# A change to a kernel

A Trainium2 kernel in raw Bass. Each change is traced through the code before it is run; then its result is given, and at the end why.

## The kernel

This version passes the check below. Parts that the changes do not touch are left out, as marked.

~~~python
from contextlib import ExitStack
import concourse.bass as bass
from concourse import mybir
F32 = mybir.dt.float32
F32R = mybir.dt.float32r
BF16 = mybir.dt.bfloat16
I32 = mybir.dt.int32
ALU = mybir.AluOpType
ACT = mybir.ActivationFunctionType
AX = mybir.AxisListType
P = 128
LN_EPS = 1e-5
# ... lines 13 to 15 left out
U = 20
KRING = U // 2
HOTS = U // 2
# ... lines 19 to 25 left out
        self.N, self.D = x.shape
# ... lines 27 to 31 left out
        self.KD = self.D // P
# ... lines 33 to 35 left out
        self.NP = self.NB + self.NB % 2
# ... lines 37 to 50 left out
    def __init__(self, eng, sem, start=0):
        self.eng, self.sem, self.n = eng, sem, start
# ... lines 53 to 58 left out
def gps_layer(nc, x, src, dst, W_qkv, b_qkv, W_out, b_out, Wq, bq, Wk, bk, Wv, bv, Wfc, bfc,
# ... lines 60 to 62 left out
    with top:
# ... lines 64 to 68 left out
        t = {
            "ident": keep("ident", [P, P]),
            "ident16": keep("ident16", [P, P], BF16),
# ... lines 72 to 79 left out
        t["x1"] = keep("x1", [P, z.NP + 1, z.D])
        t["stats2"] = keep("stats2", [P, z.NP, 6])
        with ExitStack() as first:
# ... lines 83 to 97 left out
            t["gram"] = sb("gram", [P, z.KD, z.D + 1])
            with ExitStack() as qs:
# ... lines 100 to 105 stand in the diff
                score_stage(nc, z, t, k_tab, v_tab, x_buf)
            sb, _, sem = allocators(nc, first)
# ... lines 108 to 115 left out
def project_stage(nc, z, t, x, src, dst, W_qkv, b_qkv, W_out, b_out, Wq, bq, Wk, bk, Wv, bv, Wfc, bfc,
                  k_tab):
    N, D, H, KD, NB, NP, NT, E = z.N, z.D, z.H, z.KD, z.NB, z.NP, z.NT, z.E
# ... lines 119 to 124 left out
    XT = ceil_div(NB - 1, XPARTS)
    with ExitStack() as st:
# ... lines 127 to 143 stand in the diff
        pack_rows = sb("pack_rows", [P, z.TG, P])
        dstT = sb("dstT", [P, TW])
# ... lines 146 to 162 left out
        inside = sb("inside", [P, z.SPAD])
        wk = sb("wk", [P, KD, D])
# ... lines 165 to 173 stand in the diff
        cleared, eyes, consts, selectors = sem("cleared"), sem("eyes"), sem("consts"), sem("selectors")
# ... lines 175 to 188 stand in the diff
                pool.memset(src_rows[:, :, :], 0).then_inc(cleared, 1)
                pool.memset(dst_rows[:, :, :], (1 << PACK_BITS) - 1).then_inc(cleared, 1)
                pool.memset(count[:, :], 0.0).then_inc(cleared, 1)
                for eye in (t["ident"], t["ident16"]):
                    pool.memset(eye[:, :], 0.0).then_inc(eyes, 1)
                pool.wait_ge(eyes, 2)
                for eye in (t["ident"], t["ident16"]):
# ... lines 196 to 199 left out
                pool.memset(xn[:, :, D:D + 2], 1.0).then_inc(consts, 1)
                pool.memset(t["ones"][:, :], 1.0).then_inc(consts, 1)
                pool.memset(zrow[:, :], 0.0).then_inc(consts, 1)
# ... lines 203 to 227 left out
                pool.tensor_scalar(var_eps[:, :], mv[:, :, 1], LN_EPS, None, ALU.add).then_inc(rooted, 1)
                pool.memset(minus_half[:, :], -0.5).then_inc(rooted, 1)
                pool.wait_ge(rooted, 2)
                pool.tensor_tensor(rstd[:, :], var_eps[:, :], minus_half[:, :], ALU.pow).then_inc(ln, 1)
                pool.sem_inc(q_split, 4)
                with pool.Fori(0, NP // 2) as i:
                    for j in range(2):
                        part = [t["q3"][:, bass.ds(i * (2 * 3 * D) + (3 * j + m) * D, D)] for m in range(3)]
                        pool.wait_ge(q_out, i * 4 + (2 * j + 2))
                        pool.sem_inc(passed, 1)
                        pool.tensor_tensor(q_rest[:, j, :], qf[:, j, :], part[0], ALU.subtract).then_inc(q_split, 1)
# ... lines 239 to 241 left out
                        pool.sem_inc(passed, 1)
                        pool.tensor_tensor(part[2], q_rest[:, j, :], part[1], ALU.subtract).then_inc(q_split, 1)
            @block.sync
            def _(sp):
# ... lines 246 to 260 left out
                with sp.Fori(0, NP // 2) as i:
                    for j in range(2):
# ... lines 263 to 266 left out
                        sp.sem_inc(k_free, 1)
            @block.scalar
            def _(act):
# ... lines 270 to 278 left out
                def copy_turned(tile, slot):
                    act.wait_ge(turned, tile + 1)
                    act.activation(xnT_now[:, slot, :, :], ps_T[:, slot, 0:KD * P].rearrange("p (k c) -> p k c", k=KD),
                                   ACT.Copy).then_inc(xnT_ready, 1)
                    act.activation(t["xnT"][:, :, bass.ds(tile * P, P)],
                                   ps_T[:, slot, 0:KD * P].rearrange("p (k c) -> p k c", k=KD),
                                   ACT.Copy).then_inc(xnT_ready, 1)
                act.sem_inc(xnT_ready, 1)
                for n, w_t in enumerate((t["wkT"], t["wvT"], t["wfcT"])):
                    act.wait_ge(w_turned, n + 1)
                    act.activation(w_t[:, :, :].rearrange("p k n -> p (k n)"), ps_qkv[:, 1, 1, :], ACT.Copy)\
                        .then_inc(w_copied, 1)
                act.wait_ge(consts, 2)
                for k in range(KD):
                    act.activation(t["bq_wide"][:, k, :], t["ones"][:, :], ACT.Copy, scale=bq_col[:, k:k + 1])\
                        .then_inc(w_copied, 1)
                copy_turned(0, 0)
                with act.Fori(0, NP // 2) as i:
                    for j in range(2):
                        tile = i * 2 + j
                        act.wait_ge(qkv_done, tile + 1)
                        copy_turned(tile + 1, (j + 1) % 2)
            @block.vector
            def _(dve):
                def normalise(tile, slot):
                    dve.tensor_scalar(xn[:, slot, 0:D], xt[:, bass.ds(tile, 1), :], mv[:, bass.ds(tile, 1), 0],
                                      rstd[:, bass.ds(tile, 1)], ALU.subtract, ALU.mult).then_inc(xn_ready, 1)
# ... lines 306 to 308 left out
                dve.scalar_tensor_tensor(out=pack_rows[:, :, :], in0=src_rows[:, :, :], scalar=float(1 << PACK_BITS),
                                         in1=dst_rows[:, :, :], op0=ALU.mult, op1=ALU.add).then_inc(tab_rows, 1)
# ... lines 311 to 322 left out
                for i in range(NP + 1):
                    dve.bn_aggr(mv[:, i, :], stats[:, i, :]).then_inc(ln, 1)
# ... lines 325 to 331 left out
                c.add(dve.tensor_tensor(pack_diff[:, LEFT:LEFT + TW - 1], packT[:, 0:TW - 1], packT[:, 1:TW],
                                        ALU.subtract))
# ... lines 334 to 349 left out
                c.add(dve.tensor_tensor(first_diag[:, :], first_step[:, :], t["ident"][:, 0:NP], ALU.mult))
# ... lines 351 to 357 left out
                dve.sem_inc(k_free, 2)
                dve.sem_inc(qkv_free, 3)
                base = c.n
                dve.wait_ge(w_in, 32)
# ... lines 362 to 368 stand in the diff
                                                 in1=pack_diff[:, bass.ds(LEFT - 1 - tile, z.SPAD)],
                                                 op0=ALU.is_ge, op1=ALU.mult).then_inc(tab, 1)
                        dve.wait_ge(tab, i * 4 + (base + 2 * j + 1))
                        dve.tensor_tensor(pack_step[:, :], pack_step[:, :], moved[:, :], ALU.add).then_inc(tab, 1)
                        dve.wait_ge(qkv_done, tile + 2)
                        dve.wait_ge(q_split, i * 6 + (3 * j + 1))
                        dve.wait_ge(k_free, tile + 1)
                        q16 = t["q3"][:, bass.ds(i * (2 * 3 * D) + 3 * j * D, D)]
                        for part, o, signal in ((0, qf[:, j, :], q_out), (0, q16, q_out),
                                                (1, k_out_sb[:, j, :], k_out)):
                            cols = slice(part * z.DH, (part + 1) * z.DH)
# ... lines 380 to 385 left out
                        dve.sem_inc(qkv_free, 1)
# ... lines 387 to 396 left out
                c.add(dve.scalar_tensor_tensor(out=t["dst_rel"][:, :], in0=win_f[:, :], scalar=-float(P),
                                               in1=dst_f[:, :], op0=ALU.mult, op1=ALU.add))
# ... lines 399 to 401 left out
                c.add(dve.scalar_tensor_tensor(out=inside[:, :], in0=t["dst_rel"][:, :], scalar=float(P),
                                               in1=inside[:, :], op0=ALU.is_lt, op1=ALU.mult))
                c.settle()
                c.add(dve.scalar_tensor_tensor(out=moved[:, :], in0=dst_f[:, :], scalar=1.0,
# ... lines 406 to 413 stand in the diff
                    pe.wait_ge(xn_ready, tile + 1)
                    for k in range(KD):
                        last = pe.transpose(ps_T[:, slot, k * P:(k + 1) * P], xn[:, slot, k * P:(k + 1) * P],
# ... lines 417 to 423 stand in the diff
                    for g in range(z.TG):
                        last = pe.transpose(ps_qkv[:, 0, r, g * P:(g + 1) * P], edge_rows[:, g, :], t["ident"][:, :])
                last.then_inc(tab_turned, 1)
                pe.wait_ge(mix_in, 16 * 11)
                for n, w_sb in enumerate((wk, wv, wfc)):
                    if n:
                        pe.wait_ge(w_copied, n)
# ... lines 431 to 434 left out
                    last.then_inc(w_turned, 1)
                pe.wait_ge(consts, 7 + P // z.DH)
                pe.wait_ge(tab, 3 + NB - 1)
                pe.matmul(ps_qkv[:, 1, 0, 0:NP], t["ones"][:, :], count[:, :], start=True, stop=True)\
                    .then_inc(tab_counted, 1)
# ... lines 440 to 458 stand in the diff
                            for k in range(KD):
                                qk_cols = wqkv[:, k, a * W3:(a + 1) * W3].rearrange(
                                    "p (h c) -> p h c", c=3 * z.DH)[:, :, 0:2 * z.DH]
                                last = pe.matmul(ps_qkv[:, j, a, 0:W2].rearrange("p (h c) -> p h c", c=2 * z.DH),
# ... lines 463 to 472 stand in the diff
    loops = ((0, NP // 2, True), (NP // 2, STEPS // U - NP // 2, False))
    assert NP // 2 < STEPS // U
    with ExitStack() as st:
        sb, ps, sem = allocators(nc, st)
        k_in = sb("k_in", [P, KRING, D])
        index = sb("index", [P, U], I32)
        hot = sb("hot", [P, HOTS, P], BF16)
        hotT = sb("hotT", [P, 4, P], BF16)
        prod = sb("prod", [P, 4, D])
# ... lines 482 to 488 stand in the diff
        staged, hot_ready, hot_turned, hotT_ready = (sem("staged"), sem("hot_ready"), sem("hot_turned"),
                                                     sem("hotT_ready"))
# ... lines 491 to 496 stand in the diff
            @block.sync
            def _(sp):
# ... lines 499 to 503 left out
                sp.sem_inc(v_free, 1)
                with sp.Fori(0, NP) as i:
                    sp.wait_ge(v_ready, i + 2)
                    sp.dma_start(v_tab[bass.ds(i * P, P), :], v_out[:, :]).then_inc(v_sent, 16)
                    sp.wait_ge(v_sent, i * 16 + 16)
                    sp.sem_inc(v_free, 1)
            @block.gpsimd
            def _(pool):
                pool.memset(zeros[:, :], 0.0).then_inc(zeroed, 1)
                with pool.Fori(0, STEPS // U) as i:
                    for j in range(U):
# ... lines 515 to 518 left out
                        pool.sem_inc(passed, 1)
                        pool.indirect_dma_start(k_in[:, r, :], None, k_tab,
                                                bass.IndirectOffsetOnAxis(ap=index[:, j:j + 1], axis=0))\
                            .then_inc(k_landed[r // 2], 16)
            @block.scalar
            def _(act):
                for first, count, with_v in loops:
                    at = first * U
                    with act.Fori(0, count) as i:
                        for j in range(U):
                            if with_v and j % HALF == 0:
                                tile = i * 2 + j // HALF
                                act.wait_ge(v_done, i * 2 + (j // HALF + 1))
# ... lines 532 to 539 stand in the diff
                    dve.tensor_scalar(hot[:, slot, :], t["lane"][:, :], t["dst_rel"][:, bass.ds(s, 1)], None,
                                      ALU.is_equal).then_inc(hot_ready, 1)
                def stage_indices(column, s):
                    dve.tensor_copy(index[:, column:column + HALF], t["src_step"][:, bass.ds(s, HALF)])\
                        .then_inc(staged, 1)
                stage_indices(0, 0)
                stage_indices(HALF, HALF)
                dve.sem_inc(dot_done, KRING)
                dve.sem_inc(score_done, 4)
                dve.sem_inc(v_ready, 1)
# ... lines 550 to 552 left out
                for first, count, with_v in loops:
                    at = first * U
                    with dve.Fori(0, count) as i:
                        for j in range(0, U, 2):
                            r, a = j % KRING, j % 4
                            dve.wait_ge(q_ready, i * U + (at + j + 2))
                            dve.wait_ge(k_landed[r // 2], i * 64 + (64 * first + 32 * (j // KRING + 1)))
                            dve.wait_ge(score_done, i * U + (at + j + 2))
                            dve.tensor_tensor(prod[:, a:a + 2, :], k_in[:, r:r + 2, :], ps_q[:, a:a + 2, :],
                                              ALU.mult).then_inc(dot_done, 2)
                            for m in range(2):
                                one_hot(i * U + (at + j + m + AHEAD), (j + m + AHEAD) % HOTS)
                            dve.wait_ge(dot_done, i * U + (at + j + 2 + KRING))
                            dve.tensor_reduce(t["scores"][:, bass.ds(i * U + (at + j), 2), :],
                                              prod[:, a:a + 2, :].rearrange("p a (h c) -> p a h c", h=H),
# ... lines 568 to 573 stand in the diff
                                dve.wait_ge(v_free, i * 2 + (m + 1))
                                dve.tensor_tensor(v_out[:, :].rearrange("p (h c) -> p h c", h=H),
                                                  ps_v[:, 0:D].rearrange("p (h c) -> p h c", h=H),
                                                  t["bqkv"][:, :].rearrange("p (h c) -> p h c", h=H)[:, :, 2 * z.DH:],
                                                  ALU.add).then_inc(v_ready, 1)
            @block.tensor
# ... lines 580 to 587 stand in the diff
                    at = first * U
# ... lines 589 to 596 stand in the diff
                                                 t["q3"][:, bass.ds(node_tile[j] * (3 * D) + m * D, D)],
                                                 start=(m == 0), stop=(m == 2))
                            last.then_inc(q_ready, 1)
                            if with_v and j % HALF == 3:
                                m = j // HALF
                                pe.wait_ge(x_copied, i * 2 + (m + 1))
                                pe.wait_ge(v_ready, i * 2 + (m + 1))
                                for k in range(KD):
                                    v_cols = t["wqkv"][:, k, :].rearrange("p (h c) -> p h c", h=H)[:, :, 2 * z.DH:]
# ... lines 606 to 611 stand in the diff
    return [eng.snap(r, min_val=0, max_val=highest) for r in regs]
def softmax_stage(nc, z, t, v_tab):
    H, CJ, SPAD, D, KD, N = z.H, z.CJ, z.SPAD, z.D, z.KD, z.N
# ... lines 615 to 619 left out
    with ExitStack() as st:
        sb, ps, sem = allocators(nc, st)
# ... lines 622 to 624 left out
        S = sb("S", [P, L])
# ... lines 626 to 648 left out
        gram, rows = t["gram"], t["mix_rows"]
        ps_in = ps("ps_in", [P, 4, 512])
        ps_small = ps("ps_small", [P, 2, 512])
        ps_mix = ps("ps_mix", [P, KD, 512])
# ... lines 653 to 658 left out
        with nc.Block() as block:
# ... lines 660 to 740 left out
            def _(act):
                for n in range(2 * NG):
                    act.wait_ge(turned_in, n + 1)
                    g = n % NG
                    act.activation((keyT if n < NG else S)[:, g * GJ * P:(g + 1) * GJ * P], ps_in[:, n % 4, :],
                                   ACT.Copy, scale=1.0 if n < NG else COEF).then_inc(copied_in, 1)
                act.wait_ge(v, 3)
                act.activation(pen[:, :], starts[:, :], ACT.Copy, scale=-BIG).then_inc(act_done, 1)
                act.wait_ge(mix_pe, 1)
                act.activation(s_row[:, :], ps_mix[0:1, 0, 0:D], ACT.Copy).then_inc(mix_act, 1)
                act.activation(k_sum[:, :], ps_mix[0:1, 1, 0:D], ACT.Copy).then_inc(mix_act, 1)
                act.wait_ge(mix_pe, 2)
                act.activation(gk[:, :, :], ps_mix[:, :, 0:D], ACT.Copy).then_inc(mix_act, 1)
                act.wait_ge(mix_pe, 3)
                for k in range(KD):
                    act.activation(vk[:, k, :], ps_mix[:, k, k * P:(k + 1) * P], ACT.Copy).then_inc(mix_act, 1)
                for step, o in ((4, rfc), (5, t["mix_rhs"])):
                    act.wait_ge(mix_pe, step)
                    act.activation(o[:, :, :], ps_mix[:, :, 0:D], ACT.Copy).then_inc(mix_act, 1)
                act.wait_ge(mix_pe, 6)
                act.activation(t["out_bias"][:, :], ps_mix[:, 0, 0:D], ACT.Copy).then_inc(mix_act, 1)
# ... lines 762 to 766 left out
            def _(dve):
# ... lines 768 to 795 left out
                dve.sem_inc(swept, 1)
# ... lines 797 to 818 left out
                dve.sem_inc(swept, 1)
# ... lines 820 to 834 left out
                for g in range(NG):
                    cols = slice(g * GJ * P, (g + 1) * GJ * P)
                    dve.tensor_tensor(S[:, cols], S[:, cols], fwd[:, cols], ALU.subtract).then_inc(shifted, 1)
# ... lines 838 to 847 left out
def message_stage(nc, z, t, v_tab):
    D, H = z.D, z.H
    W = D + H
    HALF = U // 2
    ZSPLIT = z.NP // 2
    with ExitStack() as st:
        sb, ps, sem = allocators(nc, st)
        v_in, index, v_landed = t["v_in"], t["index_v"], t["v_landed"]
        hot = sb("hot_v", [P, 4, P])
# ... lines 857 to 859 left out
        staged, hot_ready, v_used, exp_ready = sem("staged_v"), sem("hot_v_ready"), sem("v_used"), sem("exp_ready")
# ... lines 861 to 863 left out
        with nc.Block() as block:
            @block.gpsimd
            def _(pool):
                pool.memset(t["acc"][:, ZSPLIT:, :], 0.0).then_inc(acc_zero_pool, 1)
                with pool.Fori(0, z.STEPS // U - 1) as i:
                    for j in range(U):
                        if j % HALF == 0:
                            pool.wait_ge(v_used, i * U + (j + HALF))
                            pool.wait_ge(staged, i * 2 + (j // HALF + 1))
                            pool.sem_inc(passed, 1)
# ... lines 874 to 879 left out
            def _(act):
# ... lines 881 to 883 left out
                def distances(s, slot):
                    for m in range(2):
                        act.activation(far[:, slot + m, :], t["lane"][:, :], ACT.Abs, scale=-1.0,
                                       bias=t["dst_rel"][:, bass.ds(s + m, 1)]).then_inc(far_ready, 1)
# ... lines 888 to 903 left out
            def _(dve):
                def weight(s, r, slot):
                    dve.tensor_tensor(weighted[:, slot:slot + 2, 0:D].rearrange("p a (h c) -> p a h c", h=H),
                                      v_in[:, r:r + 2, :].rearrange("p a (h c) -> p a h c", h=H),
                                      t["scores"][:, bass.ds(s, 2), :].unsqueeze(3)
                                      .to_broadcast([P, 2, H, z.DH]), ALU.mult).then_inc(v_used, 2)
                dve.sem_inc(added, 4)
# ... lines 911 to 915 left out
                with dve.Fori(0, z.STEPS // U) as i:
                    node_tile = load_windows(dve, t["window"], i, z.NB - 1)
                    for j in range(0, U, 2):
# ... lines 919 to 921 left out
                        if j % HALF == HALF - 2:
                            a = j + 2 - HALF
                            dve.tensor_copy(index[:, a:a + HALF],
                                            t["src_step"][:, bass.ds(i * U + (U + a), HALF)]).then_inc(staged, 1)
# ... lines 926 to 932 left out
            def _(pe):
                pe.sem_inc(summed, 1)
# ... lines 935 to 943 left out
def sublayer_stage(nc, z, t):
    D, H, KD, NB, NP, NT, N = z.D, z.H, z.KD, z.NB, z.NP, z.NT, z.N
    with ExitStack() as st:
        sb, ps, sem = allocators(nc, st)
# ... lines 948 to 957 left out
        msg_ready, turned, copied, out_done, evac = (sem("msg_ready"), sem("turned2"), sem("copied2"),
                                                     sem("out_done"), sem("evac2"))
        with nc.Block() as block:
            @block.scalar
            def _(act):
                def copy_turned(tile, slot):
                    act.wait_ge(turned, tile + 1)
                    act.activation(msgT[:, slot, :, :], ps_T[:, slot, 0:KD * P].rearrange("p (k c) -> p k c", k=KD),
                                   ACT.Copy).then_inc(copied, 1)
                    act.activation(xT_now[:, slot, :, :], t["xnT"][:, :, bass.ds(tile * P, P)],
                                   ACT.Copy).then_inc(copied, 1)
# ... lines 969 to 972 left out
            def _(dve):
# ... lines 974 to 976 left out
                def finish(i, j):
# ... lines 978 to 981 left out
                    rows = t["x1"][:, bass.ds(tile, 1), :]
                    dve.tensor_tensor(rows, rows, part[:, j, :].unsqueeze(1), ALU.add).then_inc(evac, 1)
                    dve.wait_ge(evac, i * 4 + (2 * j + 6))
                    dve.sem_inc(passed, 1)
                    dve.bn_stats(t["stats2"][:, bass.ds(tile, 1), :], rows).then_inc(ln2, 1)
                dve.sem_inc(evac, 4)
                with dve.Fori(0, NP // 2) as i:
# ... lines 989 to 991 left out
            def _(pool):
                def message(tile, slot):
                    pool.tensor_tensor(msg[:, slot, :].rearrange("p (h c) -> p h c", h=H),
                                       t["acc"][:, bass.ds(tile, 1), 0:D].rearrange("p a (h c) -> p (a h) c", h=H),
                                       rden[:, bass.ds(tile, 1), :].rearrange("p a h -> p (a h)").unsqueeze(2)
                                       .to_broadcast([P, H, z.DH]), ALU.mult).then_inc(msg_ready, 1)
# ... lines 998 to 1000 left out
                with pool.Fori(0, NP // 2 - 1) as i:
                    for j in range(2):
                        tile = i * 2 + j
                        pool.wait_ge(turned, tile + 1)
                        pool.sem_inc(passed_msg, 1)
                        message(tile + 2, j)
            @block.tensor
            def _(pe):
                def turn(tile, slot):
# ... lines 1010 to 1013 left out
                    last.then_inc(turned, 1)
# ... lines 1015 to 1028 left out
                with pe.Fori(0, NP // 2 - 1) as i:
                    for j in range(2):
                        tile_sum(i, j, True)
                for j in range(2):
                    tile_sum(NP // 2 - 1, j, j == 0)
# ... lines 1034 to 1039 stand in the diff
    FAR = 1 << 20
    with ExitStack() as st:
        sb, ps, sem = allocators(nc, st)
        h = sb("h", [P, NP, D])
        hT = sb("hT", [P, 2, 2 * KD, P])
        mv = sb("mv2", [P, NP, 2])
        rstd = sb("rstd2", [P, NP])
        var_eps = sb("var_eps2", [P, NP])
        minus_half = sb("minus_half2", [P, NP])
# ... lines 1049 to 1099 left out
        ready, small_in, ln2, rooted = sem("ready"), sem("small_in"), sem("ln2_aggr"), sem("rooted2")
        h_ready, turned, hT_ready, logit_done, logit_out = (
            sem("h_ready"), sem("turned3"), sem("hT_ready"), sem("logit_done"), sem("logit_out"))
# ... lines 1103 to 1116 left out
        with nc.Block() as block:
            @block.sync
            def _(sp):
                def load_w1(e):
                    sp.dma_start(w1_raw[:, :, :],
                                 w1[bass.ds(e, 1), :, :].rearrange("a (k p) f -> p (a k) f", p=P)).then_inc(w1_in, 16)
                def load_w2(e):
                    sp.dma_start(w2_raw[:, :, :],
                                 w2[bass.ds(e, 1), :, :].rearrange("a (k p) d -> p (a k) d", p=P)).then_inc(w2_in, 16)
                def load_b2(e, slot):
                    sp.dma_start(b2_wide[:, slot, :],
                                 b2[bass.ds(e, 1), :].rearrange("a d -> (a d)").partition_broadcast(P))\
                        .then_inc(b2_in[slot], 16)
                def load_rows(e, slot):
                    sp.dma_start(xb[:, slot, :, :],
                                 x_buf[bass.ds(e * CAP_ROWS, CAP_ROWS), :].rearrange("(c p) d -> p c d", p=P))\
                        .then_inc(xb_in[slot], 16)
                def store_rows(e, slot):
                    sp.dma_start(y_buf[bass.ds(e * CAP_ROWS, CAP_ROWS), :].rearrange("(c p) d -> p c d", p=P),
# ... lines 1136 to 1149 left out
                with sp.Fori(0, X // 2 - 1) as i:
                    for j in range(2):
# ... lines 1152 to 1161 left out
                        sp.sem_inc(y_free, 1)
# ... lines 1163 to 1167 left out
                for g, (a, b) in enumerate(groups):
                    b = min(b, NB - 1)
                    sp.wait_ge(x2_ready, g + 1)
                    if b > a:
                        sp.dma_start(out[a * P:b * P, :].rearrange("(n p) d -> p n d", p=P), t["x1"][:, a:b, :])\
                            .then_inc(out_sent, 16)
                sp.dma_start(out[(NB - 1) * P:N, :], t["x1"][0:NT, NB - 1, :]).then_inc(out_sent, 16)
                sp.wait_ge(out_sent, 16 * (ceil_div(NB - 1, YT) + 1))
            @block.gpsimd
            def _(pool):
                pool.memset(minus_half[:, :], -0.5).then_inc(rooted, 1)
# ... lines 1179 to 1185 stand in the diff
                pool.memset(hid[:, :, CAP:CAP_ROWS], 0.0).then_inc(ready, 1)
                pool.iota(lane_less[:, :], [[1, X]], base=-X, channel_multiplier=0,
# ... lines 1188 to 1194 left out
                pool.tensor_tensor(w1_lo[:, :, :], w1_raw[:, :, :], w1_hi[:, :, :], ALU.subtract).then_inc(w1_split, 1)
                pool.wait_ge(route_done, 1)
                for n in range(NB):
                    pool.indirect_dma_start(x_buf, bass.IndirectOffsetOnAxis(ap=to_row[:, n:n + 1], axis=0),
                                            h[:, n, :], None, bounds_check=X * CAP_ROWS - 1,
                                            oob_is_err=False).then_inc(scattered, 16)
                def low_w2(highs):
                    pool.wait_ge(w2_hi_ready, highs)
                    pool.tensor_tensor(w2_lo[:, :, :], w2_raw[:, :, :], w2_hi[:, :, :], ALU.subtract)\
                        .then_inc(w2_split, 1)
                with pool.Fori(0, X - 1) as i:
                    low_w2(i * 2 + 2)
                    pool.wait_ge(w1_hi_ready, i * 2 + 4)
                    pool.tensor_tensor(w1_lo[:, :, :], w1_raw[:, :, :], w1_hi[:, :, :], ALU.subtract)\
# ... lines 1209 to 1213 left out
                for n in range(NB):
                    pool.indirect_dma_start(h[:, n, :], None, y_buf,
                                            bass.IndirectOffsetOnAxis(ap=from_row[:, n:n + 1], axis=0))\
                        .then_inc(y_back[n // YT], 16)
            @block.scalar
            def _(act):
                def high_w1(half):
                    act.activation(w1_hi[:, half, :], w1_raw[:, half, :], ACT.Copy).then_inc(w1_hi_ready, 1)
                def high_w2(half):
                    chunks = slice(half * FT // 2, (half + 1) * FT // 2)
                    act.activation(w2_hi[:, chunks, :], w2_raw[:, chunks, :], ACT.Copy).then_inc(w2_hi_ready, 1)
                act.wait_ge(b1_turned, 1)
                act.activation(b1T[:, :], ps_y[:, 0, 0:X * FT], ACT.Copy).then_inc(b1_ready, 1)
                for pair in range(NP // 2):
                    act.wait_ge(turned, pair + 1)
                    act.activation(hT[:, pair % 2, :, :], ps_T[:, pair % 2, :].rearrange("p (k c) -> p k c", c=P),
                                   ACT.Copy).then_inc(hT_ready, 1)
# ... lines 1231 to 1235 left out
                def copy_rows(turns):
                    act.wait_ge(xb_turned, turns)
                    for k in range(KD):
                        act.activation(xbT_hi[:, k, :], ps_T[:, k, :], ACT.Copy).then_inc(xbT_hi_ready, 1)
                def hidden(i, j, more):
                    for f in range(FT):
# ... lines 1242 to 1244 left out
                        act.activation(hid[:, f % 2, 0:CAP], ps_h[:, f % 2, 0:CAP], ACT.Relu,
                                       bias=b1T[:, bass.ds(i * (2 * FT) + (j * FT + f), 1)]).then_inc(hid_ready, 1)
# ... lines 1247 to 1257 left out
                with act.Fori(0, X // 2 - 1) as i:
# ... lines 1259 to 1262 left out
                for g, (a, b) in enumerate(groups):
                    act.wait_ge(y_back[g], 16 * (b - a))
                    for n in range(a, b):
                        act.activation(h[:, n, :], h[:, n, :], ACT.Copy, scale=weight[:, n:n + 1]).then_inc(y_scaled, 1)
            @block.vector
            def _(dve):
                dve.sem_inc(y_ready, 1)
                for n in range(NP):
                    dve.bn_aggr(mv[:, n, :], t["stats2"][:, n, :]).then_inc(ln2, 1)
# ... lines 1272 to 1280 stand in the diff
                    .then_inc(logit_out, 1)
                dve.wait_ge(logit_out, 1)
# ... lines 1283 to 1290 left out
                dve.tensor_tensor(logits[:, :, :], logits[:, :, :], wide(top[:, :]), ALU.subtract).then_inc(exps, 1)
# ... lines 1292 to 1296 left out
                run(dve.tensor_tensor(is_top[:, :, :], is_top[:, :, :],
                                      lane_less[:, :].unsqueeze(1).to_broadcast([P, NP, X]), ALU.mult))
# ... lines 1299 to 1308 left out
                run(dve.tensor_tensor(running[:, :, :], running[:, :, :], tile_total[:, :, :], ALU.subtract))
                run(dve.tensor_tensor(rank[:, :, :], running[:, :, :],
                                      ps_s[:, 0, 0:NP * X].rearrange("p (t e) -> p t e", e=X), ALU.add))
                run(dve.tensor_tensor(rank[:, :, :], rank[:, :, :], chosen[:, :, :], ALU.mult))
                run(dve.tensor_reduce(pos[:, :], rank[:, :, :], AX.X, ALU.add))
                run(dve.tensor_scalar(kept[:, :], pos[:, :], float(CAP), None, ALU.is_le))
                run(dve.tensor_tensor(weight[:, :], prob[:, :], kept[:, :], ALU.mult))
                run(dve.tensor_scalar(dropped[:, :], dropped[:, :], 0.0, None, ALU.is_ge))
                run(dve.tensor_tensor(dropped[:, :], dropped[:, :], kept[:, :], ALU.is_ge))
                run(dve.tensor_scalar(first_row[:, :], choice[:, :], float(X), float(CAP_ROWS), ALU.add, ALU.mult))
                run(dve.tensor_scalar(pos_c[:, :], pos[:, :], float(CAP), -1.0, ALU.min, ALU.add))
                run(dve.tensor_tensor(row_f[:, 0, :], first_row[:, :], pos_c[:, :], ALU.add))
                run(dve.scalar_tensor_tensor(out=row_f[:, 1, :], in0=dropped[:, :], scalar=float(FAR),
                                             in1=row_f[:, 0, :], op0=ALU.mult, op1=ALU.add))
                run(dve.tensor_copy(from_row[:, :], row_f[:, 0, :]))
                run(dve.tensor_copy(to_row[:, :], row_f[:, 1, :]))
                dve.sem_inc(route_done, 1)
                dve.sem_inc(y_free, 2)
                def split_rows(done):
                    for k in range(KD):
                        dve.wait_ge(xbT_hi_ready, done + k + 1)
                        dve.tensor_tensor(xbT_lo[:, k, :], ps_T[:, k, :], xbT_hi[:, k, :], ALU.subtract)\
                            .then_inc(xbT_lo_ready, 1)
                def expert(i, j, more):
                    for f in range(FT):
# ... lines 1334 to 1337 left out
                        dve.tensor_tensor(hid_lo[:, f, :], hid[:, f % 2, :], hid_hi[:, f, :],
                                          ALU.subtract).then_inc(hid_split, 1)
# ... lines 1340 to 1354 left out
                for g, (a, b) in enumerate(groups):
# ... lines 1356 to 1366 left out
                    dve.tensor_tensor(t["x1"][:, a:b, :], t["x1"][:, a:b, :], pos_part, ALU.add).then_inc(x2_ready, 1)
                    dve.wait_ge(x2_ready, g + 1)
            @block.tensor
            def _(pe):
                pe.wait_ge(small_in, 48)
                pe.transpose(ps_y[:, 0, 0:X * FT], b1_rows[:, :], t["ident"][0:X * FT, 0:X * FT]).then_inc(b1_turned, 1)
                def turn(pair):
                    for m in range(2):
                        pe.wait_ge(h_ready, pair * 2 + m + 1)
# ... lines 1376 to 1378 left out
                    last.then_inc(turned, 1)
# ... lines 1380 to 1429 left out
                pe.sem_inc(y_done, 1)
# ... lines 1431 to 1454 left out
~~~

## The check

Each version is built for the chip and then run in the instruction-level simulator with its race detector on. The run must end, and the outputs must be finite and agree with the reference within bounds. A version can fail by a data race, a semaphore race, a deadlock, NaN or inf, wrong values, a read of memory that it has not written, or a refusal by the build. The simulator fills memory that was never written with NaN and refuses most reads of bytes that still belong to an earlier tile.

## Change 1, to the kernel above

~~~diff
--- before.py
+++ after.py
@@ -100,6 +100,10 @@
                 sb, _, _ = allocators(nc, qs)
                 t["wqkv"] = sb("wqkv", [P, z.KD, 3 * z.D])
                 t["bqkv"] = sb("bqkv", [P, 3 * z.D])
+                t["xn"] = sb("xn", [P, 2, z.D + 2])
+                t["mv"] = sb("mv", [P, z.NP + 1, 2])
+                t["rstd"] = sb("rstd", [P, z.NP + 1])
+                t["zrow"] = sb("zrow", [1, 512])
                 t["q3"] = sb("q3", [P, z.NP * 3 * z.D], BF16)
                 project_stage(nc, z, t, x, src, dst, W_qkv, b_qkv, W_out, b_out, Wq, bq, Wk, bk, Wv, bv,
                               Wfc, bfc, k_tab)
@@ -127,17 +131,14 @@
         sb, ps, sem = allocators(nc, st)
         xt = t["x1"]
         stats = sb("stats", [P, NP + 1, 6])
-        mv = sb("mv", [P, NP + 1, 2])
-        rstd = sb("rstd", [P, NP + 1])
         var_eps = sb("var_eps", [P, NP + 1])
         minus_half = sb("minus_half", [P, NP + 1])
-        xn = sb("xn", [P, 2, D + 2])
+        xn, mv, rstd, zrow = t["xn"], t["mv"], t["rstd"], t["zrow"]
         xnT_now = sb("xnT_now", [P, 2, KD, P])
         wqkv, bqkv = t["wqkv"], t["bqkv"]
         qf = sb("qf", [P, 2, D])
         q_rest = sb("q_rest", [P, 2, D])
         k_out_sb = sb("k_out_sb", [P, 2, D])
-        zrow = sb("zrow", [1, 512])
         dst_rows = sb("dst_rows", [P, z.TG, P], I32)
         src_rows = sb("src_rows", [P, z.TG, P], I32)
         dst_rows_f = sb("dst_rows_f", [P, z.TG, P])
@@ -165,9 +166,7 @@
         wv = sb("wv", [P, KD, D])
         wfc = sb("wfc", [P, KD, D])
         bq_col = sb("bq_col", [P, KD])
-        gram = t["gram"]
         ps_T = ps("ps_T", [P, 2, 512])
-        ps_G = ps("ps_G", [P, KD, 512])
         ps_qkv = ps("ps_qkv", [P, 2, 2, 512])
         rooted = sem("rooted")
         passed = sem("passed")
@@ -175,14 +174,14 @@
         x_in = [sem(f"x_in{part}") for part in range(XPARTS + 1)]
         w_in, mix_in, edges_in = sem("w_in"), sem("mix_in"), sem("edges_in")
         ln, xn_ready, turned, xnT_ready = sem("ln"), sem("xn_ready"), sem("turned"), sem("xnT_ready")
-        gram_done, qkv_done, qkv_free = sem("gram_done"), sem("qkv_done"), sem("qkv_free")
+        qkv_done, qkv_free = sem("qkv_done"), sem("qkv_free")
         q_out, k_out = sem("q_out"), sem("k_out")
         q_split = sem("q_split")
         k_sent = [sem("k_sent0"), sem("k_sent1")]
         k_free = sem("k_free")
         tab, tab_rows, tab_turned, tab_counted = sem("tab"), sem("tab_rows"), sem("tab_turned"), sem("tab_counted")
         tab_started = sem("tab_started")
-        w_turned, w_copied, gram_out = sem("w_turned"), sem("w_copied"), sem("gram_out")
+        w_turned, w_copied = sem("w_turned"), sem("w_copied")
         with nc.Block() as block:
             @block.gpsimd
             def _(pool):
@@ -362,7 +361,7 @@
                 with dve.Fori(0, NP // 2) as i:
                     for j in range(2):
                         tile = i * 2 + j
-                        dve.wait_ge(gram_done, tile + 1)
+                        dve.wait_ge(turned, tile + 1)
                         normalise(tile + 1, (j + 1) % 2)
                         dve.scalar_tensor_tensor(out=moved[:, :], in0=step_no[:, :],
                                                  scalar=first_step[:, bass.ds(tile, 1)],
@@ -406,8 +405,6 @@
                                                in1=inside[:, :], op0=ALU.add, op1=ALU.mult))
                 c.settle()
                 c.add(dve.tensor_scalar(t["key"][:, :], moved[:, :], -1.0, None, ALU.add))
-                dve.wait_ge(gram_done, NP + 2)
-                dve.tensor_copy(gram[:, :, :], ps_G[:, :, 0:D + 1]).then_inc(gram_out, 1)
             @block.tensor
             def _(pe):
                 def turn(tile, slot):
@@ -417,7 +414,6 @@
                                             t["ident"][:, :])
                     last.then_inc(turned, 1)
                 pe.sem_inc(qkv_done, 1)
-                pe.sem_inc(gram_done, 1)
                 pe.wait_ge(eyes, 4)
                 pe.wait_ge(tab_rows, 1)
                 for r, edge_rows in enumerate((dst_rows_f, pack_rows)):
@@ -440,19 +436,12 @@
                 pe.wait_ge(tab_started, 1)
                 pe.matmul(ps_qkv[:, 1, 0, 0:z.SPAD], t["ones"][0:NP, :], started[0:NP, :], start=True, stop=True)\
                     .then_inc(tab_counted, 1)
-                for k in range(KD):
-                    pe.matmul(ps_G[:, k, 0:D + 2], zrow[:, 0:P], zrow[:, 0:D + 2], start=True, stop=False,
-                              skip_group_check=True)
                 turn(0, 0)
                 pe.wait_ge(w_copied, 3)
                 pe.wait_ge(w_in, 32)
                 with pe.Fori(0, NP // 2) as i:
                     for j in range(2):
                         tile = i * 2 + j
-                        for k in range(KD):
-                            last = pe.matmul(ps_G[:, k, 0:D + 2], xn[:, j, k * P:(k + 1) * P], xn[:, j, :],
-                                             start=False, stop=False, skip_group_check=True)
-                        last.then_inc(gram_done, 1)
                         pe.wait_ge(xnT_ready, tile * 2 + 2)
                         pe.wait_ge(qkv_free, tile + 2)
                         for a in range(2):
@@ -463,10 +452,6 @@
                                                  xnT_now[:, j, k, :], qk_cols, start=(k == 0), stop=(k == KD - 1))
                         last.then_inc(qkv_done, 1)
                         turn(tile + 1, (j + 1) % 2)
-                for k in range(KD):
-                    last = pe.matmul(ps_G[:, k, 0:D + 2], zrow[:, 0:P], zrow[:, 0:D + 2], start=False, stop=True,
-                                     skip_group_check=True)
-                last.then_inc(gram_done, 1)
 def score_stage(nc, z, t, k_tab, v_tab, x_buf):
     D, H, KD, NP, STEPS = z.D, z.H, z.KD, z.NP, z.STEPS
     HALF = U // 2
@@ -482,7 +467,9 @@
         zeros = sb("zeros", [P, CAP_ROWS // P * D])
         xT_v = sb("xT_v", [P, KD, P])
         v_out = sb("v_out", [P, D])
-        ps_hot = ps("ps_hot", [P, 4, 1024], BF16)
+        ps_hot = ps("ps_hot", [P, 2, 1024], BF16)
+        ps_G = ps("ps_G", [P, KD, 512])
+        xn = t["xn"]
         ps_q = ps("ps_q", [P, 4, D])
         ps_v = ps("ps_v", [P, 512])
         k_landed = [sem(f"k_landed{r}") for r in range(KRING // 2)]
@@ -491,6 +478,7 @@
         passed = sem("passed_k")
         q_ready, dot_done, score_done = sem("q_ready"), sem("dot_done"), sem("score_done")
         zeroed, padded, tail_zero = sem("zeroed"), sem("padded"), sem("tail_zero")
+        xn_ready, gram_done, gram_out = sem("xn_ready_v"), sem("gram_done"), sem("gram_out")
         x_copied, v_done, v_ready, v_sent, v_free = (sem("x_copied"), sem("v_done"), sem("v_ready"), sem("v_sent"),
                                                      sem("v_free"))
         with nc.Block() as block:
@@ -532,8 +520,11 @@
                                 act.activation(xT_v[:, :, :], t["xnT"][:, :, bass.ds(tile * P, P)],
                                                ACT.Copy).then_inc(x_copied, 1)
                             act.wait_ge(hot_turned, i * U + (at + j + 1))
-                            act.activation(hotT[:, j % 4, :], ps_hot[:, j % 4, 0:P], ACT.Copy)\
+                            act.activation(hotT[:, j % 4, :], ps_hot[:, j % 2, 0:P], ACT.Copy)\
                                 .then_inc(hotT_ready, 1)
+                    if with_v:
+                        act.wait_ge(gram_done, NP + 3)
+                        act.activation(t["gram"][:, :, :], ps_G[:, :, 0:D + 1], ACT.Copy).then_inc(gram_out, 1)
             @block.vector
             def _(dve):
                 def one_hot(s, slot):
@@ -568,6 +559,13 @@
                                               AX.X, ALU.add).then_inc(score_done, 2)
                             if j % HALF == HALF - 2:
                                 stage_indices(j + 2 - HALF, i * U + (at + U + j + 2 - HALF))
+                            if with_v and j % HALF == 0:
+                                m = j // HALF
+                                dve.wait_ge(gram_done, i * 2 + (m + 1))
+                                tile = i * 2 + m
+                                dve.tensor_scalar(xn[:, m, 0:D], t["x1"][:, bass.ds(tile, 1), :],
+                                                  t["mv"][:, bass.ds(tile, 1), 0], t["rstd"][:, bass.ds(tile, 1)],
+                                                  ALU.subtract, ALU.mult).then_inc(xn_ready, 1)
                             if with_v and j % HALF == HALF // 4 * 4:
                                 m = j // HALF
                                 dve.wait_ge(v_done, i * 2 + (m + 2))
@@ -580,8 +578,12 @@
             def _(pe):
                 def turn(s, j):
                     pe.wait_ge(hot_ready, s + 1)
-                    pe.transpose(ps_hot[:, j % 4, 0:P], hot[:, j % HOTS, :], t["ident16"][:, :]).then_inc(hot_turned, 1)
+                    pe.transpose(ps_hot[:, j % 2, 0:P], hot[:, j % HOTS, :], t["ident16"][:, :]).then_inc(hot_turned, 1)
                 pe.sem_inc(v_done, 1)
+                pe.sem_inc(gram_done, 2)
+                for k in range(KD):
+                    pe.matmul(ps_G[:, k, 0:D + 2], t["zrow"][:, 0:P], t["zrow"][:, 0:D + 2], start=True, stop=False,
+                              skip_group_check=True)
                 turn(0, 0)
                 turn(1, 1)
                 for first, count, with_v in loops:
@@ -589,8 +591,8 @@
                     with pe.Fori(0, count) as i:
                         node_tile = load_windows(pe, t["window"], i, z.NB - 1, at)
                         for j in range(U):
+                            pe.wait_ge(hotT_ready, i * U + (at + j + 1))
                             turn(i * U + (at + j + 2), (j + 2) % U)
-                            pe.wait_ge(hotT_ready, i * U + (at + j + 1))
                             pe.wait_ge(dot_done, i * U + (at + j + 1 + KRING - 4))
                             for m in range(3):
                                 last = pe.matmul(ps_q[:, j % 4, :], hotT[:, j % 4, :],
@@ -606,6 +608,18 @@
                                     last = pe.matmul(ps_v[:, 0:D].rearrange("p (h c) -> p h c", h=H), xT_v[:, k, :],
                                                      v_cols, start=(k == 0), stop=(k == KD - 1))
                                 last.then_inc(v_done, 1)
+                            if with_v and j % HALF == 7:
+                                m = j // HALF
+                                pe.wait_ge(xn_ready, i * 2 + (m + 1))
+                                for k in range(KD):
+                                    last = pe.matmul(ps_G[:, k, 0:D + 2], xn[:, m, k * P:(k + 1) * P], xn[:, m, :],
+                                                     start=False, stop=False, skip_group_check=True)
+                                last.then_inc(gram_done, 1)
+                    if with_v:
+                        for k in range(KD):
+                            last = pe.matmul(ps_G[:, k, 0:D + 2], t["zrow"][:, 0:P], t["zrow"][:, 0:D + 2],
+                                             start=False, stop=True, skip_group_check=True)
+                        last.then_inc(gram_done, 1)
 def load_windows(eng, window, i, highest, at=0):
     regs = [eng.alloc_register(f"window_{at}_{j}") for j in range(U)]
     eng.load(regs, window[0:1, bass.ds(i * U + at, U)])
@@ -1034,6 +1048,7 @@
 def expert_stage(nc, z, t, gate_w, gate_b, w1, b1, w2, b2, x_buf, y_buf, out):
     N, D, KD, NB, NP, NT, X, F, FT, CAP = z.N, z.D, z.KD, z.NB, z.NP, z.NT, z.X, z.F, z.FT, z.CAP
     CT = CAP_ROWS // P
+    FIRST = 4
     YT = 4
     groups = [(a, min(a + YT, NB)) for a in range(0, NB, YT)]
     CAPE = CAP + CAP % 2
@@ -1179,7 +1194,9 @@
                 pool.wait_ge(ln2, NP)
                 pool.tensor_scalar(var_eps[:, :], mv[:, :, 1], LN_EPS, None, ALU.add).then_inc(rooted, 1)
                 pool.wait_ge(rooted, 2)
-                pool.tensor_tensor(rstd[:, :], var_eps[:, :], minus_half[:, :], ALU.pow).then_inc(rooted, 1)
+                for tiles in (slice(0, FIRST), slice(FIRST, NP)):
+                    pool.tensor_tensor(rstd[:, tiles], var_eps[:, tiles], minus_half[:, tiles], ALU.pow)\
+                        .then_inc(rooted, 1)
                 pool.memset(upper16[:, :], 1.0).then_inc(ready, 1)
                 pool.memset(ones16[:, :], 1.0).then_inc(ready, 1)
                 pool.memset(zeros[:, :], 0.0).then_inc(ready, 1)
@@ -1272,9 +1289,11 @@
                 dve.wait_ge(ln2, NP)
                 dve.wait_ge(rooted, 3)
                 dve.wait_ge(small_in, 48)
-                with dve.Fori(0, NP) as i:
-                    dve.tensor_scalar(h[:, bass.ds(i, 1), :], t["x1"][:, bass.ds(i, 1), :], mv[:, bass.ds(i, 1), 0],
-                                      rstd[:, bass.ds(i, 1)], ALU.subtract, ALU.mult).then_inc(h_ready, 1)
+                for n in range(NP):
+                    if n == FIRST:
+                        dve.wait_ge(rooted, 4)
+                    dve.tensor_scalar(h[:, n, :], t["x1"][:, n, :], mv[:, n, 0:1], rstd[:, n:n + 1],
+                                      ALU.subtract, ALU.mult).then_inc(h_ready, 1)
                 dve.wait_ge(logit_done, 1)
                 dve.tensor_tensor(logits[:, :, :], ps_s[:, 0, 0:NP * X].rearrange("p (t e) -> p t e", e=X),
                                   gate_bias[:, :].unsqueeze(1).to_broadcast([P, NP, X]), ALU.add)\
~~~

### Trace

1. The hunks, in order.
- Lines 100: `xn`, `mv`, `rstd`, `zrow` move into the `qs` scope as `t[...]`.
- Lines 127: local allocations replaced by those names.
- Lines 165: `ps_G` and `gram` leave `project_stage`.
- Lines 175: semaphores `gram_done`, `gram_out` leave it.
- Line 362: DVE waits on `turned >= tile + 1` in place of `gram_done >= tile + 1` before `normalise`.
- Lines 406, 417, 440, 463: the gram copy, `pe.sem_inc(gram_done, 1)`, the opening, loop and closing `ps_G` matmuls are removed.
- Lines 482: `ps_hot` goes from 4 to 2 banks; `ps_G` (KD banks) joins `score_stage`.
- Lines 491: new `xn_ready_v`, `gram_done`, `gram_out`.
- Lines 532: ACT reads `ps_hot[:, j % 2]`; copies `ps_G` to `t["gram"]` after the first loop.
- Lines 568: DVE normalises `x1` into `xn[:, m]`.
- Lines 580, 589: PE writes `ps_hot[:, j % 2]`, presets `gram_done` by 2, opens `ps_G`, waits on `hotT_ready` before `turn`.
- Lines 606: gram matmuls at `j % HALF == 7`, closing matmuls.
- Lines 1034, 1179, 1272: `FIRST = 4`, split `rstd` power, unrolled normalisation.

2. PSUM space in `score_stage`. The old `project_stage` held `ps_T` 2 + `ps_G` KD + `ps_qkv` 4 banks, so KD is at most 2. The whole-bank view `ps_T[:, pair % 2, :]` into `hT[P, 2, 2 * KD, P]` gives 2·KD·128 = 512, so KD = 2 and D = 256. New total: `ps_hot` 2 × 2048 B = 4096, `ps_G` 4096, `ps_q` 4 × 1024 = 4096, `ps_v` 2048: 14336 of 16384 bytes. It fits. Every size is a multiple of 2048, so `ps_G` shares no bank with a neighbour. SBUF grows in `score_stage` by about 2064 B for `xn`, 2048 B for `zrow` and the small statistics; the total cannot be formed.

3. The changed wait in `project_stage`. Does `normalise(tile + 1, (j + 1) % 2)` overwrite a slot still being read? With the gram matmuls gone, the only printed reader of `xn` is `turn`. Tile 0: DVE writes slot 1 after `turned >= 1`; slot 1 has no earlier reader. Tile 1: DVE writes slot 0, last read by `turn(0, 0)`, which gives `turned` = 1; the wait asks 2. Tile 6: slot 1 was read by `turn(5)`, `turned` = 6, wait 7. Last, tile NP−1: wait NP, and `turned` reaches NP+1. `last.then_inc(turned, 1)` sits on the final transpose, and the Trainium skill ("TensorE: Matmul & The Clock Gate") states that matmuls start and end in program order, so it covers all KD transposes. No cycle through `turned`: `turn(tile)` needs `xn_ready >= tile + 1`, from `normalise(tile)`, whose own wait is `turned >= tile`.

4. Waits that left with the removed blocks. The loop gram matmuls carried no wait of their own. `dve.wait_ge(gram_done, NP + 2)` guarded only the copy. Is the PSUM of the stage still quiet at its end? The last PE instruction is now `turn(NP)`, and ACT's `copy_turned(NP)` waits `turned >= NP + 1`. `turn(tile + 1)` overwrites a `ps_T` slot read twice by `copy_turned(tile − 1)`: with the preset 1 those reads bring `xnT_ready` to 2·tile + 1, below PE's unchanged wait `tile * 2 + 2`. `gram_out` had no printed waiter.

5. The two-bank `ps_hot`. Step s = 0: PE waits `hotT_ready >= 1`, meaning ACT finished reading bank 0 for step 0, then `turn(2, 2)` writes bank 0. Step 1: wait 2, write bank 1. At j = 18, `(j + 2) % U` = 0, bank 0, matching `j % 2` since U = 20 is even. While PE writes bank s % 2, ACT may read step s+1 in the other bank; ACT's read of step s+2 waits `hot_turned >= s + 3`, given by that very transpose. Progress holds: copy s needs `hot_turned >= s + 1`, from `turn(s)` issued at step s−2. `hotT[:, j % 4]` reuse: copy s+4 needs `turn(s + 4)`, issued at step s+2 after the matmuls of step s, which by the order in step 3 have ended. That turn still follows those matmuls.

6. First reads under the new names. `t["zrow"]` and `xn[:, :, D:D + 2]` are set by the pool memsets in `project_stage`, through the aliases `zrow` and `xn`; `mv` by `bn_aggr`, `rstd` by the pool power, for NP+1 tiles. All outlive the stage in `qs`. `t["x1"]` is `xt`, still the raw input; the printed update to it comes in `sublayer_stage`. The operands repeat the form of `normalise`: SBUF in and out on DVE.

7. The `xn` ring in `score_stage`. `gram_done` is 2 after the preset and tile + 3 after the gram of a tile. DVE writes slot m for tile t after `gram_done >= t + 1`. Tiles 0, 1: waits 1, 2, met by the preset; the slots have no reader yet in this block. Tile 2: wait 3, the gram of tile 0, the last reader of slot 0. Tile NP−1: wait NP, the gram of tile NP−3, same slot. PE reads slot m after `xn_ready >= t + 1`, which counts from 0 with one increment per tile. Can a wait for 1 be met ambiguously by the jump to 2? The preset is one increment, issued on PE before any gram, and no gram increment can precede it or DVE's write.

8. Cycle between DVE and PE? DVE steps j = 0, 2, …; `j % 10 == 0` holds at 0 and 10. PE steps every j; 7 and 17 qualify. At j = 0 DVE has waited `q_ready >= 2` and then needs a gram from the previous trip. PE at j = 7 needs the normalise of DVE's j = 0, which, of this trip's PE steps, depends only on steps 0 and 1. At j = 10 DVE needs the gram of tile 2i−1, done at j = 17 of the previous trip. Every wait points backwards.

9. Accumulation and copy-out. The opening `start=True` matmuls write zeros over 128 partitions × 258 columns of each `ps_G` bank. The Trainium skill ("PSUM — Partial Sum Buffer") states that `first_mm` clears bits only in the bank holding the output, so the starts on `ps_q`, `ps_v` and the `ps_hot` transposes leave these banks alone (step 2). Tiles 0 to NP−1 are summed, as before. After NP grams `gram_done` = NP + 2; the closing matmuls give NP + 3, which is ACT's wait. No later PE write touches `ps_G`. ACT may read PSUM. PE issues the closing matmuls before its second loop without needing ACT: its last wait is `hotT_ready >= at`, from ACT's first loop. `turn(at)` and `turn(at + 1)` are already issued. The readers of `gram` are in a later block; those lines are left out.

10. `expert_stage`. `rooted`: memset 1, add 2, first power 3, second power 4. Could 3 come from the second power? The Trainium skill ("GPSIMD Engine Reference") states an instruction completes when all eight cores are done, each core taking its share of N before N+1, so value 3 follows the first power. DVE reads `rstd[:, 0:4]` after 3 and `rstd[:, 4:NP]` after `dve.wait_ge(rooted, 4)` at n = 4; the columns are disjoint. `mv[:, n, 0:1]` and `rstd[:, n:n + 1]` are both fp32 [P, 1]. `h_ready` still reaches NP. NP is not printed; `slice(FIRST, NP)` needs NP above 4. No printed line waits on `rooted` elsewhere.

11. Weighing. No certain fault was found. The riskiest new access is PE's transpose into `ps_hot[:, j % 2]` over a bank ACT just read, closed by the moved `pe.wait_ge(hotT_ready, i * U + (at + j + 1))`; next is the `xn` overwrite, closed by `dve.wait_ge(gram_done, i * 2 + (m + 1))`. Residual risk lies in SBUF space and left-out lines. The version is expected to pass.

Verdict before the run: it passes the check (chance of passing: 80 in 100).

### Result

The version passed the check.

## Why change 1 passed

A near version failed with a data race:

~~~text
PsumBankConflict: PSUM bank conflict (core 0): Activation READ(ps_hot) and the earlier PE WRITE(ps_hot) both use PSUM bank 0, partitions 0-31, and nothing orders them: the earlier instruction is PE instruction #184 and engine Activation is only synchronized with PE instructions through #183.
Prior Instruction I-1782 :  PE Matmult wait:S[hot_ready]>=2 out=[dt.bfloat16@ps_hot_set+512:[[2048, 128], [1, 128]]] in=[dt.bfloat16@ident16_set:[[128, 128], [1, 128]], dt.bfloat16@hot_set+128:[[1280, 128], [1, 128]]] start_tensor_calc=True stop_tensor_calc=True is_transpose=True tile_size=(128, 128) tile_position=(0, 0)  update:S[hot_turned]++1
[cut]
~~~

From that version to this one:

~~~diff
--- before.py
+++ after.py
@@ -468,5 +468,5 @@
         xT_v = sb("xT_v", [P, KD, P])
         v_out = sb("v_out", [P, D])
-        ps_hot = ps("ps_hot", [P, 4, 512], BF16)
+        ps_hot = ps("ps_hot", [P, 2, 1024], BF16)
         ps_G = ps("ps_G", [P, KD, 512])
         xn = t["xn"]
@@ -521,5 +521,5 @@
                                                ACT.Copy).then_inc(x_copied, 1)
                             act.wait_ge(hot_turned, i * U + (at + j + 1))
-                            act.activation(hotT[:, j % 4, :], ps_hot[:, j % 4, 0:P], ACT.Copy)\
+                            act.activation(hotT[:, j % 4, :], ps_hot[:, j % 2, 0:P], ACT.Copy)\
                                 .then_inc(hotT_ready, 1)
                     if with_v:
@@ -579,5 +579,5 @@
                 def turn(s, j):
                     pe.wait_ge(hot_ready, s + 1)
-                    pe.transpose(ps_hot[:, j % 4, 0:P], hot[:, j % HOTS, :], t["ident16"][:, :]).then_inc(hot_turned, 1)
+                    pe.transpose(ps_hot[:, j % 2, 0:P], hot[:, j % HOTS, :], t["ident16"][:, :]).then_inc(hot_turned, 1)
                 pe.sem_inc(v_done, 1)
                 pe.sem_inc(gram_done, 2)
@@ -592,6 +592,6 @@
                         node_tile = load_windows(pe, t["window"], i, z.NB - 1, at)
                         for j in range(U):
+                            pe.wait_ge(hotT_ready, i * U + (at + j + 1))
                             turn(i * U + (at + j + 2), (j + 2) % U)
-                            pe.wait_ge(hotT_ready, i * U + (at + j + 1))
                             pe.wait_ge(dot_done, i * U + (at + j + 1 + KRING - 4))
                             for m in range(3):
~~~

The change adds `ps_G` (KD banks) to `score_stage`, and `ps_hot` gives up room for it. How it shrinks decides the result.

The near version kept four slots as `[P, 4, 512]` bf16, 1024 B each, so slots 0 and 1 share one 2 KiB bank. PE issues `turn(0, 0)` and `turn(1, 1)` back to back, while ACT's first copy waits only `hot_turned >= 1`. The message names that write: `hot_ready>=2`, `ps_hot_set+512`, bank 0, against an ACT read of `ps_hot`, likely the copy of step 0. The columns are disjoint, but the message reports the conflict by bank and by partitions 0-31, not by address. In the kernel before the change the same `j % 4` lines were safe because `[P, 4, 1024]` gave each slot a bank.

This version keeps a bank per slot with `[P, 2, 1024]` and `j % 2`. `turn(s + 2)` now overwrites the bank that ACT read for step s, so `pe.wait_ge(hotT_ready, i * U + (at + j + 1))` moves ahead of it. ACT's next read of that bank waits `hot_turned >= s + 3`, which that transpose gives. Two banks without the moved wait: not run.

The trace in hindsight. The forecast was right. Step 5 decided it: one bank per slot, the moved `hotT_ready` wait before `turn`, and even U keeping `j % 2` aligned. Step 2 supplied the bank sizes; 4096 + 4096 + 4096 + 2048 = 14336 holds.

No step's conclusion is shown false. One clause of step 9 is inexact: `hotT_ready >= at` is PE's last wait on ACT before the closing matmuls, not its last wait, since the `dot_done` wait follows it.

Step 2 inferred KD = 2 and D = 256 from views, the shapes being left out. Step 3 rested on the printed readers of `xn` only, step 9 on left-out readers of `gram`, step 10 on an unprinted NP. The pass settles the SBUF space doubt and those left-out lines for the simulator. It does not test step 10's completion order on Pool for the chip.

To carry over. When a PSUM ring written by PE and read by ACT is shrunk to free banks, count bytes per slot against the 2 KiB bank, since two slots in one bank collide when the write of one is not ordered against the read of the other. With fewer slots, check that the reader's semaphore wait comes before the transpose that reuses the slot.
